# A change to a kernel

A Trainium2 kernel in raw Bass. Each change is traced through the code before it is run; then its result is given, and at the end why.

## The inputs

From the reference program:

~~~python
kernel_name = 'mk_conv_seq_d2_conv_nchw512_r4_034d18'
~~~

The reference program's inputs, by name, type and shape:

~~~text
x: float32 [32, 128, 32, 32]
L0_conv_W_theta: float32 [64, 128]
L0_conv_b_theta: float32 [64]
L0_conv_W_phi: float32 [64, 128]
L0_conv_b_phi: float32 [64]
L0_conv_W_fuse: float32 [128, 128]
L0_conv_b_fuse: float32 [128]
L1_conv_gn_w: float32 [128]
L1_conv_gn_b: float32 [128]
L1_conv_q_w: float32 [128, 128]
L1_conv_q_b: float32 [128]
L1_conv_k_w: float32 [128, 128]
L1_conv_k_b: float32 [128]
L1_conv_v_w: float32 [128, 128]
L1_conv_v_b: float32 [128]
L1_conv_p_w: float32 [128, 128]
L1_conv_p_b: float32 [128]
~~~

## The kernel

This version passes the check below. Parts that the changes do not touch are left out, as marked.

~~~python
from contextlib import ExitStack
from collections import namedtuple
from math import log
import concourse.bass as bass
from concourse import mybir
F32 = mybir.dt.float32
F32R = mybir.dt.float32r
F16 = mybir.dt.float16
ALU = mybir.AluOpType
ACT = mybir.ActivationFunctionType
AX = mybir.AxisListType
C = 128
D = 64
P = 128
HALF = 512
EPS = 1e-5
GROUPS = 32
SLOTS = 16
PHASE = 8
GROUP = 4
PV_LAG = 6
OUT_LAG = 10
REC_LAG = 5
Y_LAG = 2
TURNED = 3
COPIED = 0
LO_SLOTS = {0: 2, 4: 7, 8: 10, 12: 14}
COPIED_OUT_SLOTS = {0: 3, 4: 8, 8: 11, 12: 14}
PART = (0, 1, 0, 2, 1, 0, 1, 2) * 2
PARTS = 3
PAIRS = 4
E_SCALE = 32768.0
V_TOP = 16384.0
BOUND_MIN = 1e-20
NORM_MAX = 64.0
BOUNDS = {"pv": 1, "q": 2, "k": 3}
UNITS = {0: "gn1", 1: "gn2", 2: "v1", 4: "k0", 5: "k1", 6: "q0", 7: "w0", 8: "q1", 9: "mx", 10: "tp0", 11: "w1",
         12: "tp1", 14: "v0"}
STAGE = {"v1": 0, "k0": 1, "k1": 0, "q0": 1, "w0": 0, "q1": 1, "tp0": 0, "w1": 1, "tp1": 0, "v0": 1}
SPLIT_LAG = {"v1": 2, "k0": 1, "k1": 1, "q0": 1, "w0": 1, "q1": 1, "tp0": 1, "w1": 1, "tp1": 1, "v0": 1}
STAGES = 2
XR_SLOT = 0
XS_SLOT = 1
X_MAX_SLOT = 7
MX_SLOT = 9
X_SLOT = 8
X_LO_SLOTS = (9, 11)
H_SLOT = 2
H_LO_SLOTS = (3, 4)
RES_SLOTS = (5, 12)
TP_COPY_SLOT = 13
TP_COPIES = 4
INS = ["x", "w_theta_t", "w_phi_t", "w_fuse_t", "q_w_t", "k_w_t", "p_w_t", "v_w", "vectors", "ident",
       "group_avg"]
B_TP, B_FUSE, B_Q, B_K, B_V, B_P, GN_W, GN_B = range(8)
It = namedtuple("It", "i like round")
def attention_pair(nc: bass.Bass, x, w_theta_t, w_phi_t, w_fuse_t, q_w_t, k_w_t, p_w_t, v_w, vectors,
                   ident_in, group_avg_in, y):
    NB, _, N = x.shape
    KB = N // P
    assert N == PHASE * P == 2 * HALF and NB >= 8
    def tile_at(g):
        i, s = divmod(g, SLOTS)
        return int(0 <= i < NB) if s < PHASE else int(1 <= i <= NB)
    def group_at(g):
        return int(g % GROUP == GROUP - 1 and tile_at(g))
    def crossed_at(g):
        return int(tile_at(g) and g % GROUP not in (TURNED, COPIED))
    def copied_at(g):
        return int(tile_at(g) and g % GROUP == COPIED)
    def turned_at(g):
        return int(tile_at(g) and g % GROUP == TURNED)
    def unit_at(g):
        i, s = divmod(g, SLOTS)
        name = UNITS.get(s)
        if name in ("tp0", "tp1", "v0", "mx"):
            return int(-1 <= i <= NB - 2)
        if name == "v1":
            return int(0 <= i < NB)
        return int(name is not None and 1 <= i <= NB)
    def kind_at(kinds):
        return lambda g: int(UNITS.get(g % SLOTS, "-")[0] in kinds and unit_at(g))
    tp_at, staged_at, mx_at = kind_at("t"), kind_at("qkvwt"), kind_at("m")
    taken_at = kind_at("gtqkvw")
    def gn1_at(g):
        return int(UNITS.get(g % SLOTS) == "gn1" and unit_at(g))
    def h_at(g):
        i, s = divmod(g, SLOTS)
        return int(s == H_SLOT and 1 <= i <= NB)
    def x_at(g):
        i, s = divmod(g, SLOTS)
        return int(s == X_SLOT and -1 <= i <= NB - 2)
    def xr_at(g):
        i, s = divmod(g, SLOTS)
        return int(s == XR_SLOT and 0 <= i < NB)
    def out0_at(g):
        return int(group_at(g - OUT_LAG + 3) and (g - OUT_LAG) % SLOTS < PHASE)
    def out1_at(g):
        return int(group_at(g - OUT_LAG + 3) and (g - OUT_LAG) % SLOTS >= PHASE)
    def count(what, i, s):
        return sum(what(g) for g in range(-SLOTS, SLOTS * i + s))
    def value(at, it):
        now = at(it.like)
        if isinstance(it.i, int):
            return now
        return it.round * (at(it.like + 1) - now) + now
    def before(what, it, s):
        return value(lambda i: count(what, i, s), it)
    def here(what, it, s):
        return bool(what(SLOTS * it.like + s))
    def part(s):
        return PART[s % SLOTS]
    def part_before(i, s):
        g = SLOTS * i + s
        return next((p for p in range(g - 1, -1, -1) if tile_at(p) and part(p) == part(g)), None)
    def until_part_before(kind, it, s):
        return value(lambda i: count(kind, 0, (part_before(i, s) or 0) + 1), it)
    def until_stage_before(it, s):
        def last(i):
            g = SLOTS * i + s
            return next((p for p in range(g - 1, -SLOTS - 1, -1)
                         if staged_at(p) and STAGE[UNITS[p % SLOTS]] == STAGE[UNITS[s]]), -SLOTS - 1)
        return value(lambda i: count(staged_at, 0, last(i) + 1), it)
    def place(s):
        return PAIRS - 1 if s % GROUP == COPIED and s // GROUP % 2 else s % GROUP
    def same_pair(s):
        return lambda g: int(tile_at(g) and g % GROUP != TURNED and place(g) == place(s))
    def same_group(s):
        return lambda g: int(group_at(g) and g // GROUP % 2 == s // GROUP % 2)
    def or_none(value):
        return max(value, 0) if isinstance(value, int) else value
    def et_free(it, s):
        return value(lambda i: count(group_at, i - 1, s - s % GROUP + GROUP), it)
    def iterations(eng, body, first):
        for i in range(first, 2):
            body(It(i, i, 0))
        with eng.Fori(0, NB - 3) as j:
            body(It(j + 2, 2, j))
        for i in range(NB - 1, NB + 2):
            body(It(i, i, 0))
    with ExitStack() as ctx:
        def sb(name, shape, dt=F32):
            return ctx.enter_context(nc.sbuf_tensor(name, shape, dt))
        def ps(name, shape):
            return ctx.enter_context(nc.psum_tensor(name, shape, F32))
        def sem(name):
            return ctx.enter_context(nc.semaphore(name))
# ... lines 148 to 155 left out
        w_k = sb("w_k", [C, C])
        p_t = sb("p_t", [C, C])
        v_n = sb("v_n", [C, C])
        w_pv = sb("w_pv", [C, C])
        w_hl = {n: sb(f"w_{n}_hl", [C, 2, C], F16 if n in BOUNDS else F32R) for n in ("tp", "f", "q", "k", "pv")}
        xs = sb("xs", [C, N])
        xr = sb("xr", [C, N])
        x1 = sb("x1", [C, N])
        x1_res = sb("x1_res", [C, N])
        y_sb = sb("y_sb", [C, N])
        x_hi, x_lo = sb("x_hi", [C, N], F32R), sb("x_lo", [C, N], F32R)
        h = sb("h", [C, N])
        h_hi, h_lo = sb("h_hi", [C, N], F16), sb("h_lo", [C, N], F16)
        theta2 = sb("theta2", [C, N], F32R)
        phi2 = sb("phi2", [C, 2, N], F32R)
        tp_hl = sb("tp_hl", [C, 2, N], F32R)
        q_hi, q_lo = sb("q_hi", [C, N], F32R), sb("q_lo", [C, N], F32R)
        k_hi, k_lo = sb("k_hi", [C, N], F32R), sb("k_lo", [C, N], F32R)
        v_hi = [sb(f"v_hi{n}", [P, KB, C], F16) for n in range(2)]
        v_lo = [sb(f"v_lo{n}", [P, KB, C], F16) for n in range(2)]
        stage = sb("stage", [P, STAGES, HALF])
        e = sb("e", [P, N])
        e_copied = sb("e_copied", [P, N])
        neg_shifted, log_e = sb("neg_shifted", [P, 1]), sb("log_e", [P, 1])
        e_factors = sb("e_factors", [P, GROUP])
        pair = sb("pair", [P, PAIRS, 2, N], F16)
        et = sb("et", [P, SLOTS // GROUP, GROUP, 2 * KB, P], F16)
        neg_max, den, rden = sb("neg_max", [P, 4]), sb("den", [P, 2, GROUP]), sb("rden", [P, 2, GROUP])
        den_scaled = sb("den_scaled", [P, GROUP])
        ones = sb("ones", [C, P])
        w_f_abs, w_abs = sb("w_f_abs", [C, C]), {n: sb(f"w_{n}_abs", [C, C]) for n in BOUNDS}
# ... lines 187 to 193 left out
        rden_dram = nc.dram_tensor("rden_dram", (2, P, GROUP), F32).ap()
# ... lines 195 to 212 left out
        s_scores = sem("scores_ready")
# ... lines 214 to 229 left out
        s_y = sem("y_ready")
        s_unit = sem("unit_ready")
        s_evac = sem("unit_taken_by_act")
        s_w_abs = sem("weights_abs_ready")
        s_gn_abs, s_h_bound, s_h_max = sem("gn_abs_ready"), sem("h_bound_ready"), sem("h_max_ready")
        s_h_part, s_h_scale, s_gn_scaled = sem("h_part_ready"), sem("h_scale_ready"), sem("gn_scaled_ready")
        s_rows, s_filled = sem("weights_rows_scaled"), sem("weights_to_v_top")
        s_unscale = sem("unscale_ready")
        s_h_unit = sem("h_bound_product")
        s_x_max = sem("x_max_ready")
        s_x_row = sem("x_max_row_ready")
        s_bound = [sem(f"bound_ready{n}") for n in range(4)]
        s_clamped = [sem(f"bound_clamped{n}") for n in range(4)]
        s_scale = [sem(f"value_scale_ready{n}") for n in range(4)]
        s_den = sem("den_scaled_ready")
        s_tp_copy = sem("theta_phi_copied")
        s_split_hi = sem("unit_split_hi")
        s_split = sem("unit_split")
        s_xhi = sem("x_hi_ready")
        s_xsplit = sem("x_split")
        s_stats = sem("bn_stats_ready")
        s_mv = sem("mean_var_ready")
        s_dev, s_dev2 = sem("dev_ready"), sem("dev2_ready")
        s_veps, s_rstd, s_gna, s_gnt = (sem(n) for n in ("veps_ready", "rstd_ready", "gn_a_ready", "gn_t_ready"))
        s_gn = sem("gn_affine_ready")
        s_hhi = sem("h_hi_ready")
        s_h32 = sem("h_ready")
        s_carrier = sem("wait_carrier")
        s_h = sem("h_split")
        block = ctx.enter_context(nc.Block())
        LOADS0 = ((w_tp[:, 0:D], w_theta_t), (w_tp[:, D:C], w_phi_t), (vec[:, :], vectors), (w_f[:, :], w_fuse_t))
        LOADS = ((ident[:, :], ident_in), (p_t[:, :], p_w_t), (v_n[:, :], v_w), (w_q[:, :], q_w_t),
                 (w_k[:, :], k_w_t), (group_avg[:, :], group_avg_in))
        def bounds_ps(n):
            return s_ps[:, PARTS - 1, (n - 1) * C:n * C]
        SPLITS = (("tp", w_tp), ("f", w_f), ("q", w_q), ("k", w_k), ("pv", w_pv))
        @block.sync
        def _(sp):
            sp.dma_start(xs[:, :], x[0]).then_inc(s_xs, 16)
            for dst, src in LOADS0:
                sp.dma_start(dst, src).then_inc(s_wload0, 16)
            for dst, src in LOADS:
                sp.dma_start(dst, src).then_inc(s_wload, 16)
            def batch(t, b):
                return t[b] if isinstance(b, int) else t[bass.ds(b, 1)].rearrange("a c n -> c (a n)")
            def transposes(it, s):
                if here(crossed_at, it, s - 2):
                    move(it, s - 2, crossed_at, s_pair)
                for t in [t for t in COPIED_OUT_SLOTS if COPIED_OUT_SLOTS[t] == s]:
                    move(it, t, copied_at, s_copied)
            def move(it, t, kind, ready):
                if not here(kind, it, t):
                    return
                r = t % GROUP
                sp.wait_ge(ready, before(kind, it, t) + 1)
                sp.sem_inc(s_carrier)
                sp.wait_ge(s_pv, et_free(it, t))
                sp.sem_inc(s_carrier)
                sp.dma_start_transpose(et[:, t // GROUP % 4, r, :, :],
                                       pair[:, place(t), :, :].rearrange("q a n -> q (a n)")).then_inc(
                                           s_pair_t[place(t)], 16)
            def reciprocals_out(it, s):
                first = s - REC_LAG
                if not (first % GROUP == 0 and here(tile_at, it, first)):
                    return
                n, g = before(group_at, it, first), first // GROUP % 2
                sp.wait_ge(s_rden, n + 1)
                sp.sem_inc(s_carrier)
                sp.wait_ge(s_rden_row[g], 16 * before(same_group(first), it, first))
                sp.sem_inc(s_carrier)
                sp.dma_start(rden_dram[g], rden[:, g, :]).then_inc(s_rden_dram[g], 16)
            def reciprocals_in(it, s):
                first = s - REC_LAG - 1
                if not (first % GROUP == 0 and here(tile_at, it, first)):
                    return
                n, g = before(group_at, it, first), first // GROUP % 2
                sp.wait_ge(s_rden_dram[g], 16 * before(same_group(first), it, first) + 16)
                sp.sem_inc(s_carrier)
                sp.wait_ge(s_taken, or_none(n - 1))
                sp.sem_inc(s_carrier)
                sp.dma_start(rden_row[:, g, :],
                             rden_dram[g].rearrange("q t -> (q t)").partition_broadcast(P)).then_inc(s_rden_row[g], 16)
            def image_loads(it, s):
                if s == XS_SLOT and here(x_at, it, X_SLOT) and it.like != -1:
                    sp.wait_ge(s_xsplit, 2 * before(x_at, it, 0))
                    sp.sem_inc(s_carrier)
                    sp.wait_ge(s_x_max, before(x_at, it, 0))
                    sp.sem_inc(s_carrier)
                    sp.wait_ge(s_xr, before(xr_at, it, XS_SLOT))
                    sp.sem_inc(s_carrier)
                    sp.dma_start(xs[:, :], batch(x, it.i + 1)).then_inc(s_xs, 16)
            def stores(it, s):
                out = s - Y_LAG - 1
                if not here(out1_at, it, out):
                    return
                half = (out - OUT_LAG + PHASE) // GROUP
                cols = slice(half * HALF, (half + 1) * HALF)
                sp.wait_ge(s_y, before(out1_at, it, out) + 1)
                sp.sem_inc(s_carrier)
                sp.dma_start(batch(y, it.i - 2)[:, cols], y_sb[:, cols]).then_inc(s_store[half], 16)
            def body(it):
                for s in range(SLOTS):
                    reciprocals_in(it, s)
                    transposes(it, s)
                    reciprocals_out(it, s)
                    image_loads(it, s)
                    stores(it, s)
            iterations(sp, body, first=-1)
            for half in range(2):
                sp.wait_ge(s_store[half], 16 * NB)
        @block.tensor
        def _(pe):
            pe.wait_ge(s_weights, 2)
            def product(out, terms, start=True, stop=True):
                for n, (lhs_t, rhs) in enumerate(terms):
                    mm = pe.matmul(out, lhs_t, rhs, start=start and n == 0, stop=stop and n == len(terms) - 1)
                return mm
            def scores(it, s, half):
                if not here(tile_at, it, s):
                    return
                if half == 0:
                    last = part_before(it.like, s)
                    if last is not None and copied_at(last):
                        pe.wait_ge(s_exp, until_part_before(tile_at, it, s))
                    if last is not None and crossed_at(last):
                        pe.wait_ge(s_pair, until_part_before(crossed_at, it, s))
                    if last is not None and turned_at(last):
                        pe.wait_ge(s_tlo, until_part_before(turned_at, it, s))
                    if s == 0:
                        pe.wait_ge(s_tp_copy, 16 * TP_COPIES * before(mx_at, it, 0))
                    if s == PHASE:
                        pe.wait_ge(s_split, before(staged_at, it, 7))
                    if s == PHASE + GROUP:
                        pe.wait_ge(s_split, before(staged_at, it, 9))
                out = s_ps[:, part(s), half * HALF:(half + 1) * HALF]
                t = s % PHASE
                qs, ks = slice(t * P, (t + 1) * P), slice(half * HALF, (half + 1) * HALF)
                if s < PHASE:
                    mm = product(out, [(theta2[:, qs], phi2[:, 0, ks]), (theta2[:, qs], phi2[:, 1, ks])])
                else:
                    mm = product(out, [(q_hi[:, qs], k_hi[:, ks]), (q_hi[:, qs], k_lo[:, ks]),
                                       (q_lo[:, qs], k_hi[:, ks])])
                if half == 1:
                    mm.then_inc(s_scores, 1)
            def transposes(it, s):
                t = s - 1
                if not here(turned_at, it, t):
                    return
                pe.wait_ge(s_exp, before(tile_at, it, t) + 1)
                for kb in range(KB):
                    mm = pe.transpose(s_ps[:, part(t), kb * P:(kb + 1) * P], e[:, kb * P:(kb + 1) * P], ident[:, :])
                mm.then_inc(s_tr, 1)
            def values(it, s):
# ... lines 383 to 387 left out
                if quarter == 0:
# ... lines 389 to 391 left out
                    if first % SLOTS == 0:
                        pe.wait_ge(s_split, before(staged_at, it, first))
                    if first % SLOTS == PHASE:
                        pe.wait_ge(s_split, before(staged_at, it, first))
                    pe.wait_ge(s_taken, before(group_at, it, first))
                if quarter == 2:
                    if first % SLOTS == 0:
                        pe.wait_ge(s_split, before(staged_at, it, first + 3))
                    if first % SLOTS == PHASE:
                        pe.wait_ge(s_split, before(staged_at, it, first + 4))
                g = first // GROUP % 4
                for kb in (2 * quarter, 2 * quarter + 1):
# ... lines 404 to 407 left out
                if quarter == 3:
                    mm.then_inc(s_pv, 1)
            def unit(it, s):
                if not here(unit_at, it, s):
                    return
                name = UNITS[s]
                pe.wait_ge(s_evac, before(taken_at, it, s))
                pe.wait_ge(s_bound[0], before(mx_at, it, s))
                if name == "gn1":
                    pe.wait_ge(s_mv, before(gn1_at, it, s) + 1)
# ... lines 418 to 421 left out
                elif name == "mx":
                    pe.wait_ge(s_w_abs, 1)
                    pe.wait_ge(s_x_row, before(mx_at, it, s) + 1)
                    mm = pe.matmul(m_ps[:, 0:C], x_max_row[:, :], w_f_abs[:, :], start=True, stop=True)
                else:
# ... lines 427 to 448 left out
            def body(it):
                for s in range(SLOTS):
                    scores(it, s, 0)
                    scores(it, s, 1)
                    unit(it, s)
                    transposes(it, s)
                    values(it, s)
# ... lines 456 to 470 left out
        def _(act):
            act.wait_ge(s_wload0, 16 * len(LOADS0))
            nc.scalar.activation(w_tp[:, 0:D], w_tp[:, 0:D], ACT.Copy, scale=D ** -0.5).then_inc(s_scaled, 1)
            nc.scalar.activation(vec_ready[0:D, 0:1], vec[0:D, B_TP:B_TP + 1], ACT.Copy,
                                 scale=D ** -0.5).then_inc(s_scaled, 1)
            nc.scalar.activation(vec_ready[D:C, 0:1], vec[D:C, B_TP:B_TP + 1], ACT.Copy).then_inc(s_scaled, 1)
            act.wait_ge(s_scaled, 3)
            act.wait_ge(s_const, 5)
            def take_unit(it, s):
                if not here(taken_at, it, s):
                    return
                name = UNITS[s]
                act.wait_ge(s_unit, before(unit_at, it, s) + 1)
                if name == "gn1":
                    nc.scalar.activation(gmv[:, :], m_ps[:, 0:2], ACT.Copy).then_inc(s_evac, 1)
                    return
                if name == "gn2":
                    nc.scalar.activation(gvar[:, :], m_ps[:, 0:1], ACT.Identity,
                                         bias=gmv[:, 1:2]).then_inc(s_evac, 1)
                    return
                act.wait_ge(s_split, until_stage_before(it, s))
                to = stage[:, STAGE[name], :]
                if name[0] == "v":
                    act.wait_ge(s_scale[0], before(mx_at, it, s))
                    nc.scalar.activation(to, m_ps[:, :], ACT.Identity, scale=v_scale[0][:, 0:1]).then_inc(s_evac, 1)
                elif name[0] == "t":
                    nc.scalar.activation(to, m_ps[:, :], ACT.Identity, bias=vec_ready[:, 0:1]).then_inc(s_evac, 1)
                elif name[0] == "w":
                    nc.scalar.activation(to, m_ps[:, :], ACT.Copy, scale=1 / V_TOP).then_inc(s_evac, 1)
                else:
                    bias = vec_ready[:, 1:2] if name[0] == "q" else vec[:, B_K:B_K + 1]
                    nc.scalar.activation(to, m_ps[:, :], ACT.Identity, scale=unscale[name[0]][:, 0:1],
                                         bias=bias).then_inc(s_evac, 1)
            def inputs_hi(it, s):
                if here(h_at, it, s):
                    act.wait_ge(s_gn, before(h_at, it, s) + 1)
                    act.wait_ge(s_unit, before(unit_at, it, 0))
                    nc.scalar.activation(h_hi[:, :], x1[:, :], ACT.Identity, scale=gn_a[:, 0:1],
                                         bias=gn_b[:, 0:1]).then_inc(s_hhi, 1)
            def exponentials(it, s):
# ... lines 511 to 513 left out
                n, r, g = before(tile_at, it, t), part(t), t // GROUP % 2
                act.wait_ge(s_max, n + 1)
                if t % GROUP == 0:
                    act.wait_ge(s_rden, or_none(before(group_at, it, t) - 1))
                if here(turned_at, it, t):
                    act.wait_ge(s_tr, before(turned_at, it, t))
                bias, to = neg_max[:, t % 4:t % 4 + 1], e if here(turned_at, it, t) else s_ps[:, r, :]
                if here(copied_at, it, t):
                    m = before(copied_at, it, t)
                    act.wait_ge(s_copied, m)
                    nc.scalar.activation(neg_shifted[:, :], bias, ACT.Identity, bias=log_e[:, 0:1]).then_inc(s_shift, 1)
                    act.wait_ge(s_shift, m + 1)
                    bias, to = neg_shifted[:, 0:1], e_copied
                nc.scalar.activation(to[:, :], s_ps[:, r, :], ACT.Exp, bias=bias,
                                     accum_out=den[:, g, t % GROUP:t % GROUP + 1]).then_inc(s_exp, 1)
            def turned_hi(it, s):
                t = s - 2
                if not here(turned_at, it, t):
                    return
                act.wait_ge(s_tr, before(turned_at, it, t) + 1)
                act.wait_ge(s_pv, et_free(it, t))
                nc.scalar.activation(et[:, t // GROUP % 4, TURNED, 0:KB, :],
                                     s_ps[:, part(t), :].rearrange("k (b q) -> k b q", b=KB), ACT.Copy,
                                     scale=E_SCALE).then_inc(s_thi, 1)
            def pair_hi(it, s):
                t = s - 1
                if not here(tile_at, it, t) or here(turned_at, it, t):
                    return
                n, r = before(tile_at, it, t), place(t)
                act.wait_ge(s_exp, n + 1)
                act.wait_ge(s_pair_t[r], 16 * before(same_pair(t), it, t))
                if here(copied_at, it, t):
                    nc.scalar.activation(pair[:, r, 0, :], e_copied[:, :], ACT.Copy).then_inc(s_copied_hi, 1)
                    return
                nc.scalar.activation(pair[:, r, 0, :], s_ps[:, part(t), :], ACT.Copy,
                                     scale=E_SCALE).then_inc(s_pair_hi, 1)
            def tp_copies(it, s):
                if s != TP_COPY_SLOT or not here(mx_at, it, MX_SLOT):
                    return
                act.wait_ge(s_split, before(staged_at, it, s))
                act.wait_ge(s_scores, before(tile_at, it, PHASE))
                theta_hl, phi_hl = (tp_hl[rows, :, :].bitcast(F32) for rows in (slice(0, D), slice(D, C)))
                act.dma_start(phi2[0:D, :, :].bitcast(F32), phi_hl).then_inc(s_tp_copy, 16)
                act.dma_start(phi2[D:C, :, :].bitcast(F32), phi_hl).then_inc(s_tp_copy, 16)
                act.dma_start(theta2[0:D, :].bitcast(F32), theta_hl[:, 0, :]).then_inc(s_tp_copy, 16)
                act.dma_start(theta2[D:C, :].bitcast(F32), theta_hl[:, 1, :]).then_inc(s_tp_copy, 16)
            def body(it):
                for s in range(SLOTS):
                    turned_hi(it, s)
                    exponentials(it, s)
                    pair_hi(it, s)
                    take_unit(it, s)
                    inputs_hi(it, s)
                    tp_copies(it, s)
            body(It(-1, -1, 0))
            act.wait_ge(s_wload, 16 * len(LOADS))
            nc.scalar.activation(w_q[:, :], w_q[:, :], ACT.Copy, scale=C ** -0.5).then_inc(s_scaled, 1)
            nc.scalar.activation(vec_ready[:, 1:2], vec[:, B_Q:B_Q + 1], ACT.Copy,
                                 scale=C ** -0.5).then_inc(s_scaled, 1)
            act.wait_ge(s_wpv, 1)
            nc.scalar.activation(w_pv[:, :], o_ps[:, 0:C], ACT.Copy).then_inc(s_wpv_sb, 1)
            nc.scalar.activation(vec_ready[:, 2:3], o_ps[:, C:C + 1], ACT.Identity,
                                 bias=vec[:, B_P:B_P + 1]).then_inc(s_scaled, 1)
            act.wait_ge(s_scaled, 6)
            act.wait_ge(s_unscale, len(unscale))
            iterations(act, body, first=0)
        @block.vector
        def _(dve):
            def split_weights(n):
                name, w = SPLITS[n]
                nc.vector.tensor_copy(w_hl[name][:, 0, :], w[:, :]).then_inc(s_whi, 1)
                dve.wait_ge(s_whi, n + 1)
                hi = w_hl[name][:, 0, :]
                nc.vector.tensor_tensor(w_hl[name][:, 1, :], w[:, :], hi if name in BOUNDS else hi.bitcast(F32),
                                        ALU.subtract).then_inc(s_weights, 1)
            def absolute(to, of, sem):
                nc.vector.scalar_tensor_tensor(out=to, in0=of, scalar=-1.0, in1=of, op0=ALU.mult,
                                               op1=ALU.max).then_inc(sem, 1)
            def largest_bound(layer, src):
                nc.vector.tensor_reduce(bound[layer][:, :], src, AX.X, ALU.max).then_inc(s_bound[layer], 1)
            def value_scale(layer, n):
                dve.wait_ge(s_bound[layer], n)
                nc.vector.tensor_scalar(clamped[layer][:, :], bound[layer][:, :], BOUND_MIN, 1 / V_TOP, ALU.max,
                                        ALU.mult).then_inc(s_clamped[layer], 1)
                dve.wait_ge(s_clamped[layer], n)
                dve.sem_inc(s_carrier)
                nc.vector.reciprocal(v_scale[layer][:, :], clamped[layer][:, :]).then_inc(s_scale[layer], 1)
            dve.wait_ge(s_scaled, 1)
            split_weights(0)
# ... lines 603 to 607 left out
            nc.vector.scalar_tensor_tensor(out=h_bound[:, :], in0=gn_abs[:, 0:1], scalar=NORM_MAX, in1=gn_abs[:, 1:2],
                                           op0=ALU.mult, op1=ALU.add).then_inc(s_h_bound, 1)
            dve.wait_ge(s_h_bound, 1)
            nc.vector.tensor_scalar(h_max[:, :], h_bound[:, :], BOUND_MIN, 1.0, ALU.max, ALU.mult).then_inc(s_h_max, 1)
            dve.wait_ge(s_h_max, 1)
            nc.vector.tensor_scalar(h_part[:, :], h_max[:, :], 1 / V_TOP, 1.0, ALU.mult, ALU.mult).then_inc(s_h_part, 1)
            dve.wait_ge(s_h_part, 1)
            nc.vector.reciprocal(h_scale[:, :], h_part[:, :]).then_inc(s_h_scale, 1)
            dve.wait_ge(s_h_scale, 1)
            nc.vector.tensor_scalar(gn_scaled[:, :], vec[:, GN_W:GN_B + 1], h_scale[:, 0:1], 1.0, ALU.mult,
                                    ALU.mult).then_inc(s_gn_scaled, 1)
            dve.wait_ge(s_scaled, 3)
            def maxima(it, s):
                t = s - 1
                if not here(tile_at, it, t):
                    return
                dve.wait_ge(s_scores, before(tile_at, it, t) + 1)
                nc.vector.tensor_reduce(neg_max[:, t % 4:t % 4 + 1], s_ps[:, part(t), :], AX.X, ALU.max,
                                        negate=True).then_inc(s_max, 1)
            def take_lo(it, s):
                t = s - 2
                if not here(tile_at, it, t) or here(copied_at, it, t):
                    return
                r = t % GROUP
                if here(turned_at, it, t):
                    blocks = et[:, t // GROUP % 4, TURNED, :, :]
                    dve.wait_ge(s_thi, before(turned_at, it, t) + 1)
                    nc.vector.scalar_tensor_tensor(out=blocks[:, KB:2 * KB, :],
                                                   in0=s_ps[:, part(t), :].rearrange("k (b q) -> k b q", b=KB),
                                                   scalar=E_SCALE, in1=blocks[:, 0:KB, :],
                                                   op0=ALU.mult, op1=ALU.subtract).then_inc(s_tlo, 1)
                    return
                dve.wait_ge(s_pair_hi, before(crossed_at, it, t) + 1)
                nc.vector.scalar_tensor_tensor(out=pair[:, r, 1, :], in0=s_ps[:, part(t), :], scalar=E_SCALE,
                                               in1=pair[:, r, 0, :], op0=ALU.mult,
                                               op1=ALU.subtract).then_inc(s_pair, 1)
            def reciprocals(it, s):
                first = s - REC_LAG
                if not (first % GROUP == 0 and here(tile_at, it, first)):
                    return
                n, g = before(group_at, it, first), first // GROUP % 2
                layer = int(first % SLOTS >= PHASE)
                dve.wait_ge(s_exp, before(tile_at, it, first + GROUP))
                dve.wait_ge(s_scale[layer], 1 if layer else before(mx_at, it, first))
                nc.vector.scalar_tensor_tensor(out=den_scaled[:, :], in0=den[:, g, :], scalar=v_scale[layer][:, 0:1],
                                               in1=e_factors[:, :], op0=ALU.mult, op1=ALU.mult).then_inc(s_den, 1)
                dve.wait_ge(s_den, n + 1)
                dve.wait_ge(s_rden_dram[g], 16 * before(same_group(first), it, first))
                nc.vector.reciprocal(rden[:, g, :], den_scaled[:, :]).then_inc(s_rden, 1)
            def normalised(it, s):
                first = s - OUT_LAG
# ... lines 659 to 673 left out
                nc.vector.tensor_tensor(to[:, cols].rearrange("c (t q) -> c t q", t=GROUP),
                                        o_ps[:, :].rearrange("c (t q) -> c t q", t=GROUP),
                                        rden_row[:, g, :].rearrange("c (q t) -> c t q", t=GROUP),
                                        ALU.mult).then_inc(s_taken, 1)
            def statistics(it, s, half):
                if not (here(out0_at, it, s) and (s - OUT_LAG) // GROUP % 2 == half):
                    return
                n = before(out0_at, it, s)
                dve.wait_ge(s_x1, n + 1)
                nc.vector.bn_stats(stats[:, half, :], x1[:, half * HALF:(half + 1) * HALF]).then_inc(s_stats, 1)
                if half == 1:
                    dve.wait_ge(s_stats, n + 1)
                    dve.sem_inc(s_carrier)
                    nc.vector.bn_aggr(mean_var[:, :], stats[:, :, :].rearrange("p a b -> p (a b)")).then_inc(s_mv, 1)
            def x_maxima(it, s):
                if s != X_MAX_SLOT or not here(x_at, it, X_SLOT):
                    return
                n = before(x_at, it, s)
                dve.wait_ge(s_xs, 16 * (n + 1))
                dve.wait_ge(s_x_row, n)
                nc.vector.tensor_reduce(x_max[:, :], xs[:, :], AX.X, ALU.max,
                                        apply_absolute_value=True).then_inc(s_x_max, 1)
            def bound_to_scale(it, s):
                s = s - 1
                if here(mx_at, it, s):
                    value_scale(0, before(mx_at, it, s) + 1)
            def take_bounds(it, s):
                if here(mx_at, it, s - 1):
                    dve.wait_ge(s_unit, before(unit_at, it, s - 1) + 1)
                    largest_bound(0, m_ps[:, 0:C])
            def body(it):
                for s in range(SLOTS):
                    take_bounds(it, s)
                    maxima(it, s)
                    normalised(it, s)
                    take_lo(it, s)
                    reciprocals(it, s)
                    bound_to_scale(it, s)
                    x_maxima(it, s)
                    statistics(it, s - 2, 0)
                    statistics(it, s - 1, 1)
            body(It(-1, -1, 0))
            dve.wait_ge(s_scaled, 4)
            dve.wait_ge(s_wload, 16 * len(LOADS))
            dve.wait_ge(s_wpv_sb, 1)
            bounded = [(n, name, w) for n, (name, w) in enumerate(SPLITS) if name in BOUNDS]
            for m, (n, name, w) in enumerate(bounded):
                nc.vector.tensor_scalar(w[:, :], w[:, :], h_max[:, 0:1], 1.0, ALU.mult, ALU.mult).then_inc(s_rows, 1)
                dve.wait_ge(s_rows, m + 1)
                absolute(w_abs[name][:, :], w[:, :], s_w_abs)
            dve.wait_ge(s_h_unit, 1)
            for m, (n, name, w) in enumerate(bounded):
                largest_bound(BOUNDS[name], bounds_ps(BOUNDS[name]))
                value_scale(BOUNDS[name], 1)
                dve.wait_ge(s_scale[BOUNDS[name]], 1)
                nc.vector.tensor_scalar(w[:, :], w[:, :], v_scale[BOUNDS[name]][:, 0:1], 1.0, ALU.mult,
                                        ALU.mult).then_inc(s_filled, 1)
                dve.wait_ge(s_filled, m + 1)
                split_weights(n)
                if name in unscale:
                    nc.vector.tensor_scalar(unscale[name][:, :], clamped[BOUNDS[name]][:, :], 1 / V_TOP, 1.0, ALU.mult,
                                            ALU.mult).then_inc(s_unscale, 1)
            dve.wait_ge(s_scaled, 6)
            iterations(dve, body, first=0)
        @block.gpsimd
        def _(pool):
# ... lines 740 to 745 left out
            pool.wait_ge(s_wload0, 16 * len(LOADS0))
            def scaled(*args):
                pool.sem_inc(s_carrier)
                return nc.gpsimd.tensor_scalar(*args)
            def rest(out, in_, hi, sem):
                nc.gpsimd.tensor_tensor(out, in_, hi, ALU.subtract).then_inc(sem, 1)
            def split_units(it, s):
                s = next((s - lag for lag in (1, 2) if SPLIT_LAG.get(UNITS.get((s - lag) % SLOTS)) == lag), None)
                if s is None or not here(staged_at, it, s):
                    return
                name = UNITS[s % SLOTS]
                half, n = int(name[-1]), before(staged_at, it, s)
                src = stage[:, STAGE[name], :]
                pool.wait_ge(s_evac, before(taken_at, it, s) + 1)
                if name[0] == "t":
                    pool.wait_ge(s_tp_copy, 16 * TP_COPIES * or_none(before(mx_at, it, s) - 1))
                    hi, lo = (tp_hl[:, n, half * HALF:(half + 1) * HALF] for n in range(2))
                    hi_read = hi.bitcast(F32)
                elif name[0] in "qk":
                    pool.wait_ge(s_scores, before(tile_at, it, 0))
                    cols = slice(half * HALF, (half + 1) * HALF)
                    hi, lo = (t[:, cols] for t in ((q_hi, q_lo) if name[0] == "q" else (k_hi, k_lo)))
                    hi_read = hi.bitcast(F32)
                else:
                    layer = int(name[0] == "w")
                    used = 0 if layer else s - s % SLOTS + (PHASE if name == "v0" else -PHASE)
                    pool.wait_ge(s_pv, before(group_at, it, used))
                    blocks = slice(GROUP * half, GROUP * (half + 1))
                    hi, lo = (v[layer][:, blocks, :].rearrange("p b c -> p (b c)") for v in (v_hi, v_lo))
                    hi_read = hi
                scaled(hi, src, 1.0, 1.0, ALU.mult, ALU.mult).then_inc(s_split_hi, 1)
                pool.wait_ge(s_split_hi, n + 1)
                rest(lo, src, hi_read, s_split)
            def group_norm(it, s):
                if UNITS.get(s) == "gn1" and here(unit_at, it, s):
                    n = before(h_at, it, 0)
                    pool.wait_ge(s_evac, before(taken_at, it, s) + 1)
                    nc.gpsimd.tensor_tensor(dev[:, :], mean_var[:, 0:1], gmv[:, 0:1], ALU.subtract).then_inc(s_dev, 1)
                    pool.wait_ge(s_dev, n + 1)
                    nc.gpsimd.tensor_tensor(dev2[:, :], dev[:, :], dev[:, :], ALU.mult).then_inc(s_dev2, 1)
                if UNITS.get(s) == "gn2" and here(unit_at, it, s):
                    n = before(h_at, it, 0)
                    pool.wait_ge(s_evac, before(taken_at, it, s) + 1)
                    scaled(gvar_eps[:, :], gvar[:, :], EPS, 1.0, ALU.add, ALU.mult).then_inc(s_veps, 1)
                    pool.wait_ge(s_veps, n + 1)
                    nc.gpsimd.tensor_tensor(rstd[:, :], gvar_eps[:, :], neg_half[:, :], ALU.pow).then_inc(s_rstd, 1)
                    pool.wait_ge(s_rstd, n + 1)
                    nc.gpsimd.tensor_tensor(gn_a[:, :], rstd[:, :], gn_scaled[:, 0:1], ALU.mult).then_inc(s_gna, 1)
                    pool.wait_ge(s_gna, n + 1)
                    nc.gpsimd.tensor_tensor(gn_t[:, :], gmv[:, 0:1], gn_a[:, :], ALU.mult).then_inc(s_gnt, 1)
                    pool.wait_ge(s_gnt, n + 1)
                    nc.gpsimd.tensor_tensor(gn_b[:, :], gn_scaled[:, 1:2], gn_t[:, :],
                                            ALU.subtract).then_inc(s_gn, 1)
            def inputs(it, s):
                if here(h_at, it, s):
# ... lines 801 to 810 left out
                if here(x_at, it, s):
                    n = before(x_at, it, s)
                    pool.wait_ge(s_xs, 16 * (n + 1))
                    pool.wait_ge(s_unit, before(unit_at, it, 3))
                    scaled(x_hi[:, :], xs[:, :], 1.0, 1.0, ALU.mult, ALU.mult).then_inc(s_xhi, 1)
                    pool.wait_ge(s_x_max, n + 1)
                    pool.wait_ge(s_bound[0], n)
                    scaled(x_max_row[:, :], ones[:, :], x_max[:, 0:1], 1.0, ALU.mult, ALU.mult).then_inc(s_x_row, 1)
                if s in X_LO_SLOTS and here(x_at, it, X_SLOT):
                    half = X_LO_SLOTS.index(s)
# ... lines 821 to 823 left out
            def copied_lo(it, s):
                for t in [t for t in LO_SLOTS if LO_SLOTS[t] == s]:
                    if here(copied_at, it, t):
                        pool.wait_ge(s_copied_hi, before(copied_at, it, t) + 1)
                        rest(pair[:, place(t), 1, :], e_copied[:, :], pair[:, place(t), 0, :], s_copied)
            def outputs(it, s):
                first = s - OUT_LAG
                half = first // GROUP % 2
                cols = slice(half * HALF, (half + 1) * HALF)
                if here(out0_at, it, s):
                    pool.wait_ge(s_taken, before(group_at, it, first) + 1)
                    pool.wait_ge(s_xr, before(xr_at, it, s))
                    nc.gpsimd.tensor_tensor(x1[:, cols], x1[:, cols], xr[:, cols], ALU.add).then_inc(s_x1, 1)
            def second_outputs(it, s):
                first = s - OUT_LAG
                half = first // GROUP % 2
                cols = slice(half * HALF, (half + 1) * HALF)
                if here(out1_at, it, s):
                    pool.wait_ge(s_taken, before(group_at, it, first) + 1)
                    m = before(lambda g: out1_at(g) and (g - OUT_LAG) // GROUP % 2 == half, it, s)
                    pool.wait_ge(s_copy[half], m + 1)
                    nc.gpsimd.tensor_tensor(y_sb[:, cols], y_sb[:, cols], x1_res[:, cols], ALU.add).then_inc(s_y, 1)
            def residuals(it, s):
                if here(xr_at, it, s):
                    pool.wait_ge(s_xs, 16 * before(x_at, it, s))
                    pool.wait_ge(s_x1, before(out0_at, it, s))
                    scaled(xr[:, :], xs[:, :], 1.0, vec[:, B_FUSE:B_FUSE + 1], ALU.mult, ALU.add).then_inc(s_xr, 1)
                if s in RES_SLOTS and here(h_at, it, H_SLOT):
                    half = RES_SLOTS.index(s)
                    cols = slice(half * HALF, (half + 1) * HALF)
                    pool.wait_ge(s_x1, before(out0_at, it, 0))
                    pool.wait_ge(s_y, before(out1_at, it, s))
                    scaled(x1_res[:, cols], x1[:, cols], 1.0, vec_ready[:, 2:3], ALU.mult,
                           ALU.add).then_inc(s_copy[half], 1)
            def body(it):
                for s in range(SLOTS):
                    group_norm(it, s)
                    outputs(it, s)
                    inputs(it, s)
                    split_units(it, s)
                    copied_lo(it, s)
                    second_outputs(it, s - Y_LAG)
                    residuals(it, s)
# ... lines 867 to 870 left out
def kernel(x, L0_conv_W_theta, L0_conv_b_theta, L0_conv_W_phi, L0_conv_b_phi, L0_conv_W_fuse, L0_conv_b_fuse,
# ... lines 872 to 893 left out
    args = [nc.dram_tensor(f"in_{n}", arrays[n].shape, F32, kind="ExternalInput").ap() for n in INS]
    out = nc.dram_tensor("out_y", (nb, c, hh * ww), F32, kind="ExternalOutput").ap()
# ... lines 896 to 899 left out
~~~

## The check

Each version is built for the chip and then run in the instruction-level simulator with its race detector on. The run must end, and the outputs must be finite and agree with the reference within bounds. A version can fail by a data race, a semaphore race, a deadlock, NaN or inf, wrong values, a read of memory that it has not written, or a refusal by the build. The simulator fills memory that was never written with NaN and refuses most reads of bytes that still belong to an earlier tile. The race detector takes semaphore waits and drains, with what follows from them, as order. Queue order serves between TensorE's matmuls and transposes, except in the row-tile case below; on another engine it does not order a compute instruction's write after an earlier compute instruction's read, whatever the distance. It also counts as data races, when nothing orders them, two engines on one PSUM bank and 32-partition quadrant, reads included; two matmuls from different row tiles of one tiling mode into one bank and quadrant; and two Pool instructions in which different Q7 cores both read or both write the same 16 partitions, the cores being counted from each operand's start partition. A wait on an engine's compute instruction covers its earlier compute instructions. Most reads of SBUF or PSUM bytes last written under another tensor's name are refused, padding included.

## Change 1, to the kernel above

~~~diff
--- before.py
+++ after.py
@@ -36,20 +36,19 @@
 BOUNDS = {"pv": 1, "q": 2, "k": 3}
 UNITS = {0: "gn1", 1: "gn2", 2: "v1", 4: "k0", 5: "k1", 6: "q0", 7: "w0", 8: "q1", 9: "mx", 10: "tp0", 11: "w1",
          12: "tp1", 14: "v0"}
-STAGE = {"v1": 0, "k0": 1, "k1": 0, "q0": 1, "w0": 0, "q1": 1, "tp0": 0, "w1": 1, "tp1": 0, "v0": 1}
+STAGE = {"v1": 0, "k0": 1, "k1": 0, "q0": 1, "w0": 0, "q1": 1, "tp0": 2, "w1": 1, "tp1": 0, "v0": 1}
 SPLIT_LAG = {"v1": 2, "k0": 1, "k1": 1, "q0": 1, "w0": 1, "q1": 1, "tp0": 1, "w1": 1, "tp1": 1, "v0": 1}
-STAGES = 2
+STAGES = 3
 XR_SLOT = 0
 XS_SLOT = 1
 X_MAX_SLOT = 7
-MX_SLOT = 9
 X_SLOT = 8
 X_LO_SLOTS = (9, 11)
 H_SLOT = 2
 H_LO_SLOTS = (3, 4)
 RES_SLOTS = (5, 12)
-TP_COPY_SLOT = 13
-TP_COPIES = 4
+THETA_LO_SLOTS = {12: "tp0", 14: "tp1"}
+PHI_SLOTS = {12: "tp0", 13: "tp1"}
 INS = ["x", "w_theta_t", "w_phi_t", "w_fuse_t", "q_w_t", "k_w_t", "p_w_t", "v_w", "vectors", "ident",
        "group_avg"]
 B_TP, B_FUSE, B_Q, B_K, B_V, B_P, GN_W, GN_B = range(8)
@@ -121,6 +120,8 @@
             return next((p for p in range(g - 1, -SLOTS - 1, -1)
                          if staged_at(p) and STAGE[UNITS[p % SLOTS]] == STAGE[UNITS[s]]), -SLOTS - 1)
         return value(lambda i: count(staged_at, 0, last(i) + 1), it)
+    def unit_slot(name):
+        return next((s for s, unit in UNITS.items() if unit == name), None)
     def place(s):
         return PAIRS - 1 if s % GROUP == COPIED and s // GROUP % 2 else s % GROUP
     def same_pair(s):
@@ -168,7 +169,6 @@
         h_hi, h_lo = sb("h_hi", [C, N], F16), sb("h_lo", [C, N], F16)
         theta2 = sb("theta2", [C, N], F32R)
         phi2 = sb("phi2", [C, 2, N], F32R)
-        tp_hl = sb("tp_hl", [C, 2, N], F32R)
         q_hi, q_lo = sb("q_hi", [C, N], F32R), sb("q_lo", [C, N], F32R)
         k_hi, k_lo = sb("k_hi", [C, N], F32R), sb("k_lo", [C, N], F32R)
         v_hi = [sb(f"v_hi{n}", [P, KB, C], F16) for n in range(2)]
@@ -242,7 +242,8 @@
         s_clamped = [sem(f"bound_clamped{n}") for n in range(4)]
         s_scale = [sem(f"value_scale_ready{n}") for n in range(4)]
         s_den = sem("den_scaled_ready")
-        s_tp_copy = sem("theta_phi_copied")
+        s_theta_hi, s_theta_lo = sem("theta_hi_ready"), sem("theta_lo_ready")
+        s_phi = sem("phi_twice")
         s_split_hi = sem("unit_split_hi")
         s_split = sem("unit_split")
         s_xhi = sem("x_hi_ready")
@@ -327,6 +328,15 @@
                 sp.wait_ge(s_y, before(out1_at, it, out) + 1)
                 sp.sem_inc(s_carrier)
                 sp.dma_start(batch(y, it.i - 2)[:, cols], y_sb[:, cols]).then_inc(s_store[half], 16)
+            def phi_copies(it, s):
+                unit = unit_slot(PHI_SLOTS.get(s))
+                if unit is None or not here(tp_at, it, unit):
+                    return
+                half = int(UNITS[unit][-1])
+                cols = slice(half * HALF, (half + 1) * HALF)
+                sp.wait_ge(s_split, before(staged_at, it, unit) + 1)
+                sp.sem_inc(s_carrier)
+                sp.dma_start(phi2[0:D, :, cols].bitcast(F32), phi2[D:C, :, cols].bitcast(F32)).then_inc(s_phi, 16)
             def body(it):
                 for s in range(SLOTS):
                     reciprocals_in(it, s)
@@ -334,6 +344,7 @@
                     reciprocals_out(it, s)
                     image_loads(it, s)
                     stores(it, s)
+                    phi_copies(it, s)
             iterations(sp, body, first=-1)
             for half in range(2):
                 sp.wait_ge(s_store[half], 16 * NB)
@@ -356,7 +367,9 @@
                     if last is not None and turned_at(last):
                         pe.wait_ge(s_tlo, until_part_before(turned_at, it, s))
                     if s == 0:
-                        pe.wait_ge(s_tp_copy, 16 * TP_COPIES * before(mx_at, it, 0))
+                        pe.wait_ge(s_phi, 16 * before(tp_at, it, 0))
+                        pe.wait_ge(s_theta_hi, before(tp_at, it, 0))
+                        pe.wait_ge(s_theta_lo, before(tp_at, it, 0))
                     if s == PHASE:
                         pe.wait_ge(s_split, before(staged_at, it, 7))
                     if s == PHASE + GROUP:
@@ -489,6 +502,8 @@
                                          bias=gmv[:, 1:2]).then_inc(s_evac, 1)
                     return
                 act.wait_ge(s_split, until_stage_before(it, s))
+                if name in ("tp0", "v1"):
+                    act.wait_ge(s_theta_lo, before(tp_at, it, s))
                 to = stage[:, STAGE[name], :]
                 if name[0] == "v":
                     act.wait_ge(s_scale[0], before(mx_at, it, s))
@@ -547,16 +562,6 @@
                     return
                 nc.scalar.activation(pair[:, r, 0, :], s_ps[:, part(t), :], ACT.Copy,
                                      scale=E_SCALE).then_inc(s_pair_hi, 1)
-            def tp_copies(it, s):
-                if s != TP_COPY_SLOT or not here(mx_at, it, MX_SLOT):
-                    return
-                act.wait_ge(s_split, before(staged_at, it, s))
-                act.wait_ge(s_scores, before(tile_at, it, PHASE))
-                theta_hl, phi_hl = (tp_hl[rows, :, :].bitcast(F32) for rows in (slice(0, D), slice(D, C)))
-                act.dma_start(phi2[0:D, :, :].bitcast(F32), phi_hl).then_inc(s_tp_copy, 16)
-                act.dma_start(phi2[D:C, :, :].bitcast(F32), phi_hl).then_inc(s_tp_copy, 16)
-                act.dma_start(theta2[0:D, :].bitcast(F32), theta_hl[:, 0, :]).then_inc(s_tp_copy, 16)
-                act.dma_start(theta2[D:C, :].bitcast(F32), theta_hl[:, 1, :]).then_inc(s_tp_copy, 16)
             def body(it):
                 for s in range(SLOTS):
                     turned_hi(it, s)
@@ -564,7 +569,6 @@
                     pair_hi(it, s)
                     take_unit(it, s)
                     inputs_hi(it, s)
-                    tp_copies(it, s)
             body(It(-1, -1, 0))
             act.wait_ge(s_wload, 16 * len(LOADS))
             nc.scalar.activation(w_q[:, :], w_q[:, :], ACT.Copy, scale=C ** -0.5).then_inc(s_scaled, 1)
@@ -693,6 +697,16 @@
                 dve.wait_ge(s_x_row, n)
                 nc.vector.tensor_reduce(x_max[:, :], xs[:, :], AX.X, ALU.max,
                                         apply_absolute_value=True).then_inc(s_x_max, 1)
+            def theta_lo(it, s):
+                unit = unit_slot(THETA_LO_SLOTS.get(s))
+                if unit is None or not here(tp_at, it, unit):
+                    return
+                name, n = UNITS[unit], before(tp_at, it, unit)
+                half = int(name[-1])
+                cols = slice(half * HALF, (half + 1) * HALF)
+                dve.wait_ge(s_theta_hi, n + 1)
+                nc.vector.tensor_tensor(theta2[D:C, cols], stage[0:D, STAGE[name], :], theta2[0:D, cols].bitcast(F32),
+                                        ALU.subtract).then_inc(s_theta_lo, 1)
             def bound_to_scale(it, s):
                 s = s - 1
                 if here(mx_at, it, s):
@@ -709,6 +723,7 @@
                     take_lo(it, s)
                     reciprocals(it, s)
                     bound_to_scale(it, s)
+                    theta_lo(it, s)
                     x_maxima(it, s)
                     statistics(it, s - 2, 0)
                     statistics(it, s - 1, 1)
@@ -758,8 +773,10 @@
                 src = stage[:, STAGE[name], :]
                 pool.wait_ge(s_evac, before(taken_at, it, s) + 1)
                 if name[0] == "t":
-                    pool.wait_ge(s_tp_copy, 16 * TP_COPIES * or_none(before(mx_at, it, s) - 1))
-                    hi, lo = (tp_hl[:, n, half * HALF:(half + 1) * HALF] for n in range(2))
+                    pool.wait_ge(s_scores, before(tile_at, it, PHASE))
+                    cols = slice(half * HALF, (half + 1) * HALF)
+                    scaled(theta2[0:D, cols], src[0:D, :], 1.0, 1.0, ALU.mult, ALU.mult).then_inc(s_theta_hi, 1)
+                    hi, lo = phi2[:, 0, cols], phi2[:, 1, cols]
                     hi_read = hi.bitcast(F32)
                 elif name[0] in "qk":
                     pool.wait_ge(s_scores, before(tile_at, it, 0))
~~~

### Trace

**Step 1, the hunks.**
- `STAGE["tp0"]` goes 0 to 2 and `STAGES` 2 to 3. `MX_SLOT` and the `TP_COPY` constants go; `THETA_LO_SLOTS` and `PHI_SLOTS` come in.
- `unit_slot(name)` is new. The tensor `tp_hl` is removed.
- `s_tp_copy` is replaced by `s_theta_hi`, `s_theta_lo`, `s_phi`.
- SP gains `phi_copies`: a DMA from `phi2[D:C]` to `phi2[0:D]`.
- PE at slot 0 waits on the three new semaphores.
- ACT waits on `s_theta_lo` before taking tp0 and v1, and loses `tp_copies`.
- DVE gains `theta_lo`, writing `theta2[D:C]`.
- Pool writes `theta2[0:D]` and `phi2` directly, after `s_scores`.

**Step 2, helpers and space.** `unit_slot(THETA_LO_SLOTS.get(s))` with no entry searches for None; no unit has that name, so it returns None and the function returns. "tp0" gives 10 and "tp1" gives 12. `tp_at` already exists. Space: `stage` grows by 512*4 = 2 KiB per partition while `tp_hl` frees 8 KiB, so it shrinks. Printed code keeps no use of `MX_SLOT`, `s_tp_copy` or `tp_hl`.

**Step 3, is the layout still what the product needs?** `w_tp[:, 0:D]` is theta and `D:C` is phi, so stage rows 0:64 are theta and 64:128 phi. Pool writes theta hi to `theta2[0:D]`; DVE writes stage minus hi to `theta2[D:C]`, that is theta lo. Pool writes `phi2[:, 0, cols]` and `phi2[:, 1, cols]` over all 128 rows; rows 64:128 are phi hi and lo, and rows 0:64 briefly hold theta parts. The DMA then replaces rows 0:64. The result is [hi; lo] against [phi; phi], as the four removed copies made it. `cols` covers both halves, so every byte is written before the first read.

**Step 4, operands.** In `nc.vector.tensor_tensor(theta2[D:C, cols], stage[0:D, ...], theta2[0:D, cols].bitcast(F32)` both SBUF inputs start in quadrant 0, which the Trainium skill (VectorE, two instructions with no wait) asks of two-input ops. The output starts at partition 64 with 64 partitions. Only the start of the inputs is compared there. Output is F32R from an F32 subtraction, the form `split_weights` has. Every new Pool operand starts at partition 0, so each Q7 core stays on its own 16 partitions. The DMA has equal shapes [64, 2, 512], partition in dim 0, and F32 on both sides, so no cast.

**Step 5, Pool's split.** Trip -1, slot 11: s becomes 10. It waits `s_evac`, then `s_scores` >= 0. It writes theta hi (`s_theta_hi` 1), then phi2 hi (`s_split_hi` 1), waits for that, and `rest` makes `s_split` 1. Does `rest` read hi early? No: `pool.wait_ge(s_split_hi, n + 1)`. Slot 13 repeats for tp1: `s_theta_hi` 2, `s_split` 2. Trip 0: `before(tile_at, it, PHASE)` is 8, all theta-phi tiles of the image. Trip 2: 8 + 16 + 8 = 32, again through tile 7. So the PE reads of theta2 and phi2 are finished before the overwrite. The last trip with tp is NB-2, within the loop; NB-1 and NB skip.

**Step 6, DVE's lo half.** Trip -1: slot 12 waits `s_theta_hi` >= 1, slot 14 waits >= 2. The increment comes after Pool's waits on `s_evac` and `s_scores`, so the stage write by ACT and PE's old reads of `theta2[D:C]` are both ordered. Trip 2: n = 6, wait 7; n = 7, wait 8. Pool's tp1 write touches other columns than DVE's tp0 read.

**Step 7, SP's DMA.** Slot 12, trip -1: `before(staged_at, it, 10) + 1` is 1. Slot 13: tp1 is the second staged unit there, since w1 needs i >= 1, so the wait is 2. In trip 2 w1 lies between and is counted. `s_split` comes from `rest` after hi, so both phi planes have landed, and Pool's write of rows 0:64 precedes the DMA's. Could the two DMAs sharing `s_phi` let a waiter through early? The only wait is PE's `16 * before(tp_at, it, 0)`: 32 at trip 0, 64 at trip 1, the full total. A later trip's DMA needs that trip's split, hence `s_scores` through tile 7, hence PE past this wait. The Trainium skill's warning about intermediate counts (DMA page) therefore does not bite. It also says a transpose next to ordinary DMAs needs nothing.

**Step 8, reuse of theta2 and phi2.** Next-trip Pool writes meet the older DMA read and write and the older DVE read of `theta2[0:D]`. PE waits `s_phi`, `s_theta_hi` and `s_theta_lo` at slot 0 before any score, and Pool waits for scores; closed for all three.

**Step 9, stage slots.** DVE is now a second reader of stage. Stage 2 is written only by tp0: `until_stage_before` finds the previous tp0 (trip 0: count 1), and `s_theta_lo` >= 2 covers DVE. Stage 0 after tp1: who writes next? v0 uses 1, gn1 and gn2 do not stage, so v1 at slot 2. `name in ("tp0", "v1")` waits for `before(tp_at, it, 2)`, all earlier lo halves, tp1's included. v1 exists for 0 <= i < NB, one trip after every tp1. k1, w0 and tp1 follow on ACT behind v1. tp1's own predecessors in stage 0 are read by Pool alone. Between tp0 and the slot-12 subtraction nothing writes stage 2, which is the purpose of the third slot.

**Step 10, what the removed waits carried.** ACT's slot-13 waits on `s_split` and `s_scores` vanish. Does a later ACT write lean on them? v0 has its own stage wait; `gmv` and `gvar` are rewritten after ACT's earlier `s_gn` wait in `inputs_hi`; pair writes wait `s_pair_t`. PE at slot 0 overwrites part 0, last used by tile 13, crossed, covered by `s_pair`. Pool's v writes wait `s_pv`. Parts of `values`, `unit`, `normalised`, `inputs`, `exponentials` and `kernel` are left out; nothing is claimed for them.

**Step 11, cycles.** DVE slot 12 needs Pool slot 11, which needs ACT and PE slot 10. Pool slot 10 may need `s_taken`, from an earlier DVE slot. DVE slot 14 needs Pool 13 and ACT and PE 12. SP slot 13 needs Pool 13; ACT by slot 12 needs pair transposes no later than tile 6, issued by SP at slot 8. DVE slot 13's `s_rden_dram` wait is for group 0, sent at SP slot 5. In trip -1, ACT already took tp1 inside its body(-1), before the `w_pv` stage, so DVE's new block needs only work that precedes it. ACT's v1 wait looks back to DVE slot 14 of the previous trip. No cycle appears.

**Step 12, weighing.** No fault was found in the printed lines. The riskiest access is DVE's late read of stage 0 for tp1 against ACT's next v1, closed by `act.wait_ge(s_theta_lo, before(tp_at, it, s))`. Next is the in-place phi2 DMA, closed by `s_split` before it and `s_phi` at PE. The forecast is a pass, with the left-out lines as the remaining doubt.

Verdict before the run: it passes the check (chance of passing: 87 in 100).

### Result

The version passed the check. It also gave the right result on a Trainium2 chip.

## Why change 1 passed

A near version failed with a data race:

~~~text
RaceCondition: Serialization hazard (Pool instruction with Q7 core 4 reading SBUF partitions 64-79 then Pool instruction with Q7 core 0 reading SBUF partitions 64-79): the earlier instruction is Pool instruction #14 and engine Pool is only synchronized with Pool instructions through #13 when the current instruction issues; two Q7 cores both reading, or both writing, the same 16 SBUF partitions at the same time can corrupt data and hang the Pool engine (seen on trn2 hardware). Make the Pool engine wait for the earlier instruction's completion before it issues the current one.
Earlier instruction:
[cut]
~~~

From that version to this one:

~~~diff
--- before.py
+++ after.py
@@ -777,5 +777,5 @@
                     cols = slice(half * HALF, (half + 1) * HALF)
                     scaled(theta2[0:D, cols], src[0:D, :], 1.0, 1.0, ALU.mult, ALU.mult).then_inc(s_theta_hi, 1)
-                    src, hi, lo = src[D:C, :], phi2[D:C, 0, cols], phi2[D:C, 1, cols]
+                    hi, lo = phi2[:, 0, cols], phi2[:, 1, cols]
                     hi_read = hi.bitcast(F32)
                 elif name[0] in "qk":
~~~

All Pool operands in the new "t" branch start at partition 0: `src[0:D, :]`, `theta2[0:D, cols]`, and the full-height `src`, `phi2[:, 0, cols]` and `phi2[:, 1, cols]`. The rule, a settled fact that the message enforces, counts Q7 cores from each operand's start partition. So core k always works on partitions 16k to 16k+15, and two Pool instructions never put different cores on the same 16.

The line that keeps this is `hi, lo = phi2[:, 0, cols], phi2[:, 1, cols]`. The near version narrowed it to `src[D:C, :]` with `phi2[D:C, ...]`. Core 0 then reads partitions 64-79, while an earlier full-height Pool instruction reads them with core 4. The message says Pool was synchronized only through #13 and the earlier instruction is #14.

The earlier instruction is cut from the message. It cannot be the theta copy, whose 64 rows use cores 0 to 3 only. It is likely a full-height Pool read from `inputs`, partly left out.

The full-height split also puts theta parts into `phi2[0:D]`. That is harmless: SP waits for `s_split`, then copies `phi2[D:C]` over them, and PE waits for `s_phi` before slot 0. The chip result was right; the near version on a chip: not run.

The trace in hindsight. The forecast was right. Step 4 decided it: "Every new Pool operand starts at partition 0, so each Q7 core stays on its own 16 partitions" is the exact property the near version lost. Steps 5 to 9 close the rest, and their counts recompute: `s_scores` 8 and 32, `s_phi` 32 and 64, `s_theta_lo` 2, theta numbers 6 and 7. Step 10 names some of the left-out parts and claims nothing for them. The pass settles the doubt about those parts for the simulator, and the absence of a cycle in step 11.

To carry over. When a change gives Pool work on part of the partitions, check the start partition of each operand: a slice starting at 64 gives its rows to cores 0 to 3, which needs a wait or an explicit drain after a full-height Pool instruction when both read, or both write, the same rows.
